# A change to a kernel

A Trainium2 kernel in Tile for eight cores. Each change is traced through the code before it is run; then its result is given, and at the end why.

## The inputs

From the reference program:

~~~python
kernel_name = 'mk_xattn_seq_d2_seqx_r2_ca45b9'
~~~

The reference program's inputs, by name, type and shape, before any split over the cores:

~~~text
x: bfloat16 [8, 512, 512]
ctx_1024: bfloat16 [8, 512, 512]
L0_xattn_Wq: bfloat16 [512, 512]
L0_xattn_Wk: bfloat16 [512, 512]
L0_xattn_Wv: bfloat16 [512, 512]
L1_xattn_gq: bfloat16 [512]
L1_xattn_bq: bfloat16 [512]
L1_xattn_gkv: bfloat16 [512]
L1_xattn_bkv: bfloat16 [512]
L1_xattn_Wq: bfloat16 [512, 512]
L1_xattn_Wkv: bfloat16 [512, 1024]
L1_xattn_Wproj: bfloat16 [512, 512]
L1_xattn_bproj: bfloat16 [512]
L1_xattn_gm: bfloat16 [512]
L1_xattn_bm: bfloat16 [512]
L1_xattn_W1: bfloat16 [512, 2048]
L1_xattn_b1: bfloat16 [2048]
L1_xattn_W2: bfloat16 [2048, 512]
L1_xattn_b2: bfloat16 [512]
~~~

## The kernel

This version passes the check below.

~~~python
import concourse.bass as bass
from concourse import mybir
from concourse.libnrt import (
    PhysicalAddress,
    get_dma_mask_from_physical,
    logical_to_physical_core_id,
)
from concourse.masks import make_identity
BF = mybir.dt.bfloat16
F32 = mybir.dt.float32
I32 = mybir.dt.int32
ACT = mybir.ActivationFunctionType
ALU = mybir.AluOpType
P = 128
D = 512
HID = 2048
SCALE = 32.0 ** -0.5
EPS = 1e-5
GROUP = [list(range(8))]
def input_shard_spec():
    return {}
def kernel(tc, ins, outs):
    nc = tc.nc
    x, ctx = ins["x"], ins["ctx_1024"]
    w0 = [ins["L0_xattn_Wq"], ins["L0_xattn_Wk"], ins["L0_xattn_Wv"]]
    out = outs[0]
    pid = nc.sync.partition_id()
    hf = pid % 2
    g0 = pid // 2
    V, S, T, G = nc.vector, nc.scalar, nc.tensor, nc.gpsimd
    with (
        tc.sbuf_pool(name="const", bufs=1) as cp,
        tc.sbuf_pool(name="work", bufs=1) as wp,
        tc.psum_pool(name="ps_s", bufs=2) as ps_s,
        tc.psum_pool(name="ps_a", bufs=2) as ps_a,
        tc.psum_pool(name="ps_g", bufs=2) as ps_g,
    ):
        ctx0 = cp.tile([P, 4, D], BF, tag="A", name="ctx0")
        c0v = ctx[0].rearrange("(t p) d -> p t d", p=P)
        S.dma_start(ctx0[:, 0:2], c0v[:, 0:2])
        S.dma_start(ctx0[:, 2:4], c0v[:, 2:4])
        vecs = cp.tile([40, P], BF, name="vecs")
        order = ["gkv", "bkv", "gq", "bq", "gm", "bm", "b1"]
        for i, n in enumerate(order):
            v = ins["L1_xattn_" + n]
            r = v.shape[0] // P
            S.dma_start(vecs[4 * i:4 * i + r, :], v.rearrange("(r p) -> r p", p=P))
        S.preload_act_table_set("natural_log_exp_and_others")
        w0t = cp.tile([P, 3, D], BF, name="w0t")
        x0h = cp.tile([P, 2, D], BF, name="x0h")
        for i in (1, 0):
            nc.sync.dma_start(w0t[:, i, :], w0[i][bass.ds(g0 * P, P), :])
        nc.sync.dma_start(x0h[:], x[0, bass.ds(hf * 256, 256), :].rearrange("(t p) d -> p t d", p=P))
        nc.sync.dma_start(w0t[:, 2, :], w0[2][bass.ds(g0 * P, P), :])
        yc = cp.tile([P, 4, D], BF, tag="C", name="yc")
        nc.sync.dma_start(yc[:], ctx[bass.ds(pid, 1), :, :].rearrange("a (t p) d -> p (a t) d", p=P))
        wkv = cp.tile([P, 4, 2 * D], BF, name="wkv")
        nc.sync.dma_start(wkv[:], ins["L1_xattn_Wkv"].rearrange("(k p) c -> p k c", p=P))
        xo = cp.tile([P, 4, D], BF, name="xo")
        nc.sync.dma_start(xo[:], x[bass.ds(pid, 1), :, :].rearrange("a (t p) d -> p (a t) d", p=P))
        wq = cp.tile([P, 4, D], BF, name="wq")
        nc.sync.dma_start(wq[:], ins["L1_xattn_Wq"].rearrange("(k p) c -> p k c", p=P))
        wpr = cp.tile([P, 4, D], BF, name="wpr")
        nc.sync.dma_start(wpr[:], ins["L1_xattn_Wproj"].rearrange("(k p) c -> p k c", p=P))
        w1 = cp.tile([P, 4, HID], BF, name="w1")
        nc.sync.dma_start(w1[:], ins["L1_xattn_W1"].rearrange("(k p) c -> p k c", p=P))
        w2 = cp.tile([P, 16, D], BF, name="w2")
        nc.sync.dma_start(w2[:], ins["L1_xattn_W2"].rearrange("(k p) c -> p k c", p=P))
        ident = cp.tile([P, P], BF, name="ident")
        make_identity(nc, ident[:])
        bprb = cp.tile([P, D], BF, name="bprb")
        G.dma_start(bprb[:], ins["L1_xattn_bproj"][None, :].to_broadcast([P, D]))
        b2b = cp.tile([P, D], BF, name="b2b")
        G.dma_start(b2b[:], ins["L1_xattn_b2"][None, :].to_broadcast([P, D]))
        epsc = cp.tile([P, 1], F32, name="epsc")
        V.memset(epsc[:], EPS)
        v0 = cp.tile([P, 4, 4, 33], BF, name="v0")
        V.memset(v0[:, :, :, 32:33], 1.0)
        v1 = cp.tile([P, 4, 16, 33], BF, name="v1")
        V.memset(v1[:, :, :, 32:33], 1.0)
        cols = cp.tile([P, 40], F32, name="cols")
        def col(n, k):
            i = order.index(n) * 4 + k
            return cols[:, i:i + 1]
        def transposes(pt, src, nt, k):
            for t in range(nt):
                T.transpose(pt[:, t, :], src[:, t, k * P:(k + 1) * P], ident[:])
        class Unit:
            def __init__(self, kT, qT, vaug, hbase, dst, oT, nm):
                self.kT, self.qT, self.vaug, self.hbase, self.dst, self.oT, self.nm = kT, qT, vaug, hbase, dst, oT, nm
                self.pbs = {}
                self.av = None
            def scores(self, hp, kp):
                s = ps_s.tile([P, 2, 2, 256], F32, tag="s", name="s" + self.nm)
                for k2 in range(2):
                    kc = kp * 2 + k2
                    for j in range(2):
                        r = 32 * (hp * 2 + j)
                        T.matmul(s[:, j, k2, :], self.kT[r:r + 32, kc * P:(kc + 1) * P], self.qT[r:r + 32, :],
                                 start=True, stop=True, tile_position=(r, 0))
                pb = wp.tile([P, 2, 2, 256], BF, tag="p", name="p" + self.nm, bufs=6)
                S.activation(pb[:], s[:], ACT.Exp, scale=SCALE)
                self.pbs[hp, kp] = pb
            def values(self, hp):
                if self.av is None:
                    self.av = ps_a.tile([P, 2, 4, 33], F32, tag="av", name="av" + self.nm)
                for j in range(2):
                    h = hp * 2 + j
                    for qc in range(2):
                        for kc in range(4):
                            T.matmul(self.av[:, qc, h, :], self.pbs[hp, kc // 2][:, j, kc % 2, qc * P:(qc + 1) * P],
                                     self.vaug[:, kc, self.hbase + h, :], start=kc == 0, stop=kc == 3)
            def normalize(self):
                av = self.av
                rs = wp.tile([P, 2, 4, 1], F32, tag="rs", name="rs" + self.nm, bufs=2)
                V.reciprocal(rs[:], av[:, :, :, 32:33])
                V.tensor_tensor(self.dst.rearrange("p q (h d) -> p q h d", d=32), av[:, :, :, 0:32],
                                rs[:].to_broadcast([P, 2, 4, 32]), ALU.mult)
            def to_oT(self):
                pt = ps_a.tile([P, 2, P], BF, tag="av", name="pto")
                transposes(pt, self.dst, 2, 0)
                V.tensor_copy(self.oT, pt[:].rearrange("p t q -> p (t q)"))
        def ln_stats(srcs, newton):
            n = len(srcs)
            st = wp.tile([P, n, 6], F32, tag="lnst%d" % n, name="st", bufs=2)
            mv = wp.tile([P, n, 2], F32, tag="lnmv%d" % n, name="mv", bufs=2)
            rstd = wp.tile([P, n], F32, tag="lnrs%d" % n, name="rstd", bufs=2)
            for t in range(n):
                V.bn_stats(st[:, t, :], srcs[t])
                V.bn_aggr(mv[:, t, :], st[:, t, :])
            if newton:
                va = wp.tile([P, n], F32, tag="lnva", name="va")
                V.tensor_scalar(va[:], mv[:, :, 1], EPS, None, ALU.add)
                sh = wp.tile([P, n], I32, tag="lnsh", name="sh")
                V.tensor_scalar(sh[:], va[:].bitcast(I32), 1, None, ALU.logical_shift_right)
                yv = wp.tile([P, n], F32, tag="lny", name="yv")
                V.tensor_scalar(yv[:].bitcast(I32), sh[:], -1.0, float(0x5F3759DF), ALU.mult, ALU.add)
                for it in range(3):
                    t1 = wp.tile([P, n], F32, tag="lnt1", name="t1", bufs=2)
                    V.tensor_tensor(t1[:], yv[:], yv[:], ALU.mult)
                    t2 = wp.tile([P, n], F32, tag="lnt2", name="t2", bufs=2)
                    V.scalar_tensor_tensor(t2[:], t1[:], -0.5, va[:], ALU.mult, ALU.mult)
                    ynew = rstd if it == 2 else wp.tile([P, n], F32, tag="lnyn", name="ynew", bufs=2)
                    V.scalar_tensor_tensor(ynew[:], t2[:], 1.5, yv[:], ALU.add, ALU.mult)
                    yv = ynew
            else:
                lv = wp.tile([P, n], F32, tag="lnlv", name="lv", bufs=2)
                S.activation(lv[:], mv[:, :, 1], ACT.Ln, bias=epsc[:])
                S.activation(rstd[:], lv[:], ACT.Exp, scale=-0.5)
            return mv, rstd
        def ln_apply(dst, src, mv, rstd, t):
            V.tensor_scalar(dst, src, mv[:, t, 0:1], rstd[:, t:t + 1], ALU.subtract, ALU.mult)
        def to_features(k2, dst, src, half, gname, bname, nm):
            pt = ps_g.tile([P, 2, 2, P], BF, tag="g", name="ptf" + nm)
            for kk in range(2):
                for t in range(2):
                    k = 2 * k2 + kk
                    T.transpose(pt[:, kk, t, :], src[:, 2 * half + t, k * P:(k + 1) * P], ident[:])
            for kk in range(2):
                k = 2 * k2 + kk
                V.tensor_scalar(dst[:, k, :], pt[:, kk].rearrange("p t q -> p (t q)"), col(gname, k),
                                col(bname, k), ALU.mult, ALU.add)
        manual = tc.manual_schedule(engines={mybir.EngineType.PE})
        manual.__enter__()
        ctx0T = cp.tile([P, 4, D], BF, tag="B", name="ctx0T")
        for k in range(4):
            pt = ps_g.tile([P, 4, P], BF, tag="g", name="pt")
            transposes(pt, ctx0, 4, k)
            (V.tensor_copy if k % 2 == 0 else S.copy)(ctx0T[:, k, :], pt[:].rearrange("p t q -> p (t q)"))
        w0T = cp.tile([P, 3, 4, P], BF, name="w0T")
        def w0_transpose(i, eng):
            pt = ps_g.tile([P, 4, P], BF, tag="g", name="ptw")
            for k in range(4):
                T.transpose(pt[:, k, :], w0t[:, i, k * P:(k + 1) * P], ident[:])
            eng(w0T[:, i], pt[:])
        w0_transpose(1, S.copy)
        w0_transpose(0, V.tensor_copy)
        x0T = cp.tile([P, 4, 256], BF, name="x0T")
        kT0 = cp.tile([P, D], BF, name="kT0")
        pk = ps_g.tile([P, D], F32, tag="g", name="pk")
        for k in range(4):
            T.matmul(pk[:], w0T[:, 1, k, :], ctx0T[:, k, :], start=k == 0, stop=k == 3)
        S.copy(kT0[:], pk[:])
        for k2 in range(2):
            pt = ps_g.tile([P, 2, 2, P], BF, tag="g", name="ptx")
            for kk in range(2):
                for t in range(2):
                    T.transpose(pt[:, kk, t, :], x0h[:, t, (2 * k2 + kk) * P:(2 * k2 + kk + 1) * P], ident[:])
            V.tensor_copy(x0T[:, 2 * k2:2 * k2 + 2, :], pt[:].rearrange("p k t q -> p k (t q)"))
        qT0 = cp.tile([P, 256], BF, name="qT0")
        pq = ps_g.tile([P, 256], F32, tag="g", name="pq")
        for k in range(4):
            T.matmul(pq[:], w0T[:, 0, k, :], x0T[:, k, :], start=k == 0, stop=k == 3)
        V.tensor_copy(qT0[:], pq[:])
        att = cp.tile([P, 2, P], BF, name="att")
        u0 = Unit(kT0, qT0, v0, 0, att[:], None, "0")
        u0.scores(0, 0)
        u0.scores(0, 1)
        w0_transpose(2, V.tensor_copy)
        pv = ps_g.tile([P, 4, P], F32, tag="g", name="pv")
        for kc in range(4):
            for k in range(4):
                T.matmul(pv[:, kc, :], ctx0T[:, k, kc * P:(kc + 1) * P], w0T[:, 2, k, :], start=k == 0, stop=k == 3)
        V.tensor_copy(v0[:, :, :, 0:32], pv[:].rearrange("p c (h d) -> p c h d", d=32))
        u0.scores(1, 0)
        u0.scores(1, 1)
        u0.values(0)
        u0.values(1)
        u0.normalize()
        attA = cp.tile([P, 8, 256], BF, name="attA")
        with tc.collective(replica_groups=GROUP, shared_outs=[attA[:]], sems=1) as cc:
            (recv,) = cc.sems
            inc = cc.remote_dma_broadcast_einops(attA[:], att[:].rearrange("p a b -> p (a b)"), remote_sem=recv,
                                                 repeat="R p f -> S p R f")
            cc.wait_inc(recv, inc, acquire=[attA[:]])
        pcol = ps_g.tile([P, 40], BF, tag="g", name="pcol")
        T.transpose(pcol[:], vecs[:], ident[:40, :40])
        V.tensor_copy(cols[:], pcol[:])
        yn = cp.tile([P, 4, D], BF, tag="Dd", name="yn")
        mv, rstd = ln_stats([yc[:, t, :] for t in range(4)], False)
        for t in range(4):
            ln_apply(yn[:, t, :], yc[:, t, :], mv, rstd, t)
        ynT = cp.tile([P, 4, D], BF, name="ynT")
        for k in range(4):
            pt = ps_g.tile([P, 4, P], BF, tag="g", name="pty")
            transposes(pt, yn, 4, k)
            V.tensor_scalar(ynT[:, k, :], pt[:].rearrange("p t q -> p (t q)"), col("gkv", k), col("bkv", k),
                            ALU.mult, ALU.add)
        kT = cp.tile([P, 4, D], BF, name="kT")
        def keys(g):
            pk1 = ps_g.tile([P, D], F32, tag="g", name="pk1")
            for k in range(4):
                T.matmul(pk1[:], wkv[:, k, g * P:(g + 1) * P], ynT[:, k, :], start=k == 0, stop=k == 3)
            V.tensor_copy(kT[:, g, :], pk1[:])
        def vals(g):
            pv1 = ps_g.tile([P, 4, P], F32, tag="g", name="pv1")
            for kc in range(4):
                for k in range(4):
                    T.matmul(pv1[:, kc, :], ynT[:, k, kc * P:(kc + 1) * P], wkv[:, k, D + g * P:D + (g + 1) * P],
                             start=k == 0, stop=k == 3)
            V.tensor_copy(v1[:, :, 4 * g:4 * g + 4, 0:32], pv1[:].rearrange("p c (h d) -> p c h d", d=32))
        for g in range(3):
            keys(g)
            vals(g)
        x1 = cp.tile([P, 4, D], BF, name="x1")
        xn = cp.tile([P, 4, D], BF, name="xn")
        xqT = cp.tile([P, 2, 4, 256], BF, name="xqT")
        qT = cp.tile([P, 2, 4, 256], BF, name="qT")
        av5 = attA[:].rearrange("p (g h) (q d) -> p g h q d", h=2, q=2)
        for half in range(2):
            for q in range(2):
                t = 2 * half + q
                V.tensor_tensor(x1[:, t, :].rearrange("p (g d) -> p g d", g=4),
                                xo[:, t, :].rearrange("p (g d) -> p g d", g=4),
                                av5[:, :, half, q, :], ALU.add)
            mv, rstd = ln_stats([x1[:, t, :] for t in (2 * half, 2 * half + 1)], False)
            for q in range(2):
                t = 2 * half + q
                ln_apply(xn[:, t, :], x1[:, t, :], mv, rstd, q)
        def queries(half, g):
            pq1 = ps_g.tile([P, 256], F32, tag="g", name="pq1")
            for k in range(4):
                T.matmul(pq1[:], wq[:, k, g * P:(g + 1) * P], xqT[:, half, k, :], start=k == 0, stop=k == 3)
            V.tensor_copy(qT[:, half, g, :], pq1[:])
        def q_features(half, k2):
            to_features(k2, xqT[:, half], xn, half, "gq", "bq", "q")
        o = cp.tile([P, 4, D], BF, tag="A", name="o")
        oT = cp.tile([P, 2, 4, 256], BF, name="oT")
        x1b = cp.tile([P, 4, D], BF, name="x1b")
        for t in range(4):
            G.tensor_tensor(x1b[:, t, :], x1[:, t, :], bprb[:], ALU.add)
        x2 = cp.tile([P, 4, D], BF, tag="Dd", name="x2")
        x2b = cp.tile([P, 4, D], BF, name="x2b")
        xm = cp.tile([P, 4, D], BF, tag="B", name="xm")
        xmT = cp.tile([P, 2, 4, 256], BF, name="xmT")
        h = cp.tile([P, 2, 16, 256], BF, name="h")
        y = cp.tile([P, 4, D], BF, tag="C", name="y")
        def proj(half, q):
            t = 2 * half + q
            pp = ps_g.tile([P, D], F32, tag="g", name="pp")
            for g in range(4):
                T.matmul(pp[:], oT[:, half, g, q * P:(q + 1) * P], wpr[:, g, :], start=g == 0, stop=g == 3)
            V.tensor_tensor(x2[:, t, :], pp[:], x1b[:, t, :], ALU.add)
            G.tensor_tensor(x2b[:, t, :], x2[:, t, :], b2b[:], ALU.add)
        def norm2(half):
            mv, rstd = ln_stats([x2[:, t, :] for t in (2 * half, 2 * half + 1)], half == 1)
            for q in range(2):
                t = 2 * half + q
                ln_apply(xm[:, t, :], x2[:, t, :], mv, rstd, q)
        def m_features(half, k2):
            to_features(k2, xmT[:, half], xm, half, "gm", "bm", "m")
        def mlp1(half, c):
            ph = ps_g.tile([P, 256], F32, tag="g", name="ph")
            for k in range(4):
                T.matmul(ph[:], w1[:, k, c * P:(c + 1) * P], xmT[:, half, k, :], start=k == 0, stop=k == 3)
            if half == 0:
                V.tensor_scalar(h[:, 0, c, :], ph[:], col("b1", c), None, ALU.add)
            else:
                S.activation(h[:, 1, c, :], ph[:], ACT.Gelu, bias=col("b1", c))
        def mlp2(half, q):
            t = 2 * half + q
            py = ps_g.tile([P, D], F32, tag="g", name="py")
            for c in range(16):
                T.matmul(py[:], h[:, half, c, q * P:(q + 1) * P], w2[:, c, :], start=c == 0, stop=c == 15)
            V.tensor_tensor(y[:, t, :], py[:], x2b[:, t, :], ALU.add)
        q_features(0, 0)
        q_features(0, 1)
        queries(0, 0)
        fill = {}
        def at(step, f, *a):
            fill.setdefault(step, []).append((f, a))
        at(0, queries, 0, 1)
        at(1, queries, 0, 2)
        at(2, keys, 3)
        at(3, vals, 3)
        at(4, queries, 0, 3)
        at(6, q_features, 1, 0)
        at(7, q_features, 1, 1)
        for g in range(4):
            at(8 + g, queries, 1, g)
        at(19, proj, 0, 0)
        at(20, proj, 0, 1)
        at(20, norm2, 0)
        at(24, m_features, 0, 0)
        at(24, m_features, 0, 1)
        for c in range(8):
            at(25 + c, mlp1, 0, c)
        units = []
        for half in range(2):
            for g in range(4):
                units.append(Unit(kT[:, g, :], qT[:, half, g, :], v1, 4 * g,
                                  o[:, 2 * half:2 * half + 2, g * P:(g + 1) * P], oT[:, half, g, :], "1"))
        for step in range(36):
            u, r = divmod(step, 4)
            hp, kp = divmod(r, 2)
            if u < 8:
                units[u].scores(hp, kp)
            if step >= 3 and step % 2 == 1:
                pu, pr = divmod(step - 3, 4)
                if pu < 8:
                    units[pu].values(pr // 2)
                    if pr // 2:
                        units[pu].normalize()
            if step >= 6 and (step - 6) % 4 == 0:
                pu = (step - 6) // 4
                if pu < 8:
                    units[pu].to_oT()
            for f, a in fill.get(step, []):
                f(*a)
        units[7].to_oT()
        for c in range(8, 16):
            mlp1(0, c)
        for c4 in range(4):
            S.activation(h[:, 0, 4 * c4:4 * c4 + 4, :], h[:, 0, 4 * c4:4 * c4 + 4, :], ACT.Gelu)
        proj(1, 0)
        proj(1, 1)
        norm2(1)
        mlp2(0, 0)
        mlp2(0, 1)
        m_features(1, 0)
        m_features(1, 1)
        for c in range(16):
            mlp1(1, c)
        mlp2(1, 0)
        mlp2(1, 1)
        manual.__exit__(None, None, None)
        yA = cp.tile([P, 4, 8, D], BF, name="yA")
        G.memset(yA[:], 0.0)
        with tc.collective(replica_groups=GROUP, shared_outs=[yA[:]], sems=4) as cc:
            for arm in tc.SwitchCoreId([mybir.EngineType.Pool, mybir.EngineType.SP], n=128):
                lg = arm.logical
                rank = lg % 8
                if rank:
                    root = logical_to_physical_core_id(lg - rank, arm.node_id_4, trn_type="TRN2")
                    pa = PhysicalAddress.from_phys(root, node_id=arm.node_id_4)
                    mask = get_dma_mask_from_physical(arm.pa.phys, root)
                    for t in range(4):
                        cc.remote_dma(yA[:, t, rank, :], y[:, t, :], remote_sem=cc.sems[t], pid=pa.pnc,
                                      routing_id=pa.rid, dma_engine_mask=mask)
                else:
                    cc.wait_entry_barrier(synchronizes=[yA[:]])
                    for t in range(4):
                        inc = 0
                        for r in range(1, 8):
                            src = logical_to_physical_core_id(lg + r, arm.node_id_4, trn_type="TRN2")
                            inc += bin(get_dma_mask_from_physical(src, arm.pa.phys)).count("1")
                        nc.sync.dma_start(out[0, t * P:(t + 1) * P, :], y[:, t, :])
                        cc.wait_inc(cc.sems[t], inc, acquire=[yA[:, t]])
                        nc.sync.dma_start(out[1:8, t * P:(t + 1) * P, :].rearrange("r p d -> p r d"), yA[:, t, 1:8])
~~~

## The check

Each version is built for the chip and then run in the instruction-level simulator with its race detector on. The run must end, and the outputs must be finite and agree with the reference within bounds. A version can fail by a data race, a semaphore race, a deadlock, NaN or inf, wrong values, a read of memory that it has not written, or a refusal by the build. The simulator fills memory that was never written with NaN and refuses most reads of bytes that still belong to an earlier tile. Tile gives a tile its slot at its first write; tiles of one tag take their slots in the order in which the code first writes them, while other ready work may be reordered; a deadlock over slots is found when the kernel is built. The race detector takes semaphore waits and drains, with what follows from them, as order. Queue order serves between TensorE's matmuls and transposes, except in the row-tile case below; on another engine it does not order a compute instruction's write after an earlier compute instruction's read, whatever the distance. It also counts as data races, when nothing orders them, two engines on one PSUM bank and 32-partition quadrant, reads included; two matmuls from different row tiles of one tiling mode into one bank and quadrant; and two Pool instructions in which different Q7 cores both read or both write the same 16 partitions, the cores being counted from each operand's start partition. A wait on an engine's compute instruction covers its earlier compute instructions. Most reads of SBUF or PSUM bytes last written under another tensor's name are refused, padding included.

## Change 1, to the kernel above

~~~diff
--- before.py
+++ after.py
@@ -31,7 +31,7 @@
     with (
         tc.sbuf_pool(name="const", bufs=1) as cp,
         tc.sbuf_pool(name="work", bufs=1) as wp,
-        tc.psum_pool(name="ps_s", bufs=2) as ps_s,
+        tc.psum_pool(name="ps_s", bufs=1) as ps_s,
         tc.psum_pool(name="ps_a", bufs=2) as ps_a,
         tc.psum_pool(name="ps_g", bufs=2) as ps_g,
     ):
@@ -39,12 +39,6 @@
         c0v = ctx[0].rearrange("(t p) d -> p t d", p=P)
         S.dma_start(ctx0[:, 0:2], c0v[:, 0:2])
         S.dma_start(ctx0[:, 2:4], c0v[:, 2:4])
-        vecs = cp.tile([40, P], BF, name="vecs")
-        order = ["gkv", "bkv", "gq", "bq", "gm", "bm", "b1"]
-        for i, n in enumerate(order):
-            v = ins["L1_xattn_" + n]
-            r = v.shape[0] // P
-            S.dma_start(vecs[4 * i:4 * i + r, :], v.rearrange("(r p) -> r p", p=P))
         S.preload_act_table_set("natural_log_exp_and_others")
         w0t = cp.tile([P, 3, D], BF, name="w0t")
         x0h = cp.tile([P, 2, D], BF, name="x0h")
@@ -63,11 +57,15 @@
         wpr = cp.tile([P, 4, D], BF, name="wpr")
         nc.sync.dma_start(wpr[:], ins["L1_xattn_Wproj"].rearrange("(k p) c -> p k c", p=P))
         w1 = cp.tile([P, 4, HID], BF, name="w1")
-        nc.sync.dma_start(w1[:], ins["L1_xattn_W1"].rearrange("(k p) c -> p k c", p=P))
         w2 = cp.tile([P, 16, D], BF, name="w2")
-        nc.sync.dma_start(w2[:], ins["L1_xattn_W2"].rearrange("(k p) c -> p k c", p=P))
         ident = cp.tile([P, P], BF, name="ident")
         make_identity(nc, ident[:])
+        vecs = cp.tile([40, P], BF, name="vecs")
+        order = ["gkv", "bkv", "gq", "bq", "gm", "bm", "b1"]
+        for i, n in enumerate(order):
+            v = ins["L1_xattn_" + n]
+            r = v.shape[0] // P
+            G.dma_start(vecs[4 * i:4 * i + r, :], v.rearrange("(r p) -> r p", p=P))
         bprb = cp.tile([P, D], BF, name="bprb")
         G.dma_start(bprb[:], ins["L1_xattn_bproj"][None, :].to_broadcast([P, D]))
         b2b = cp.tile([P, D], BF, name="b2b")
@@ -85,30 +83,30 @@
         def transposes(pt, src, nt, k):
             for t in range(nt):
                 T.transpose(pt[:, t, :], src[:, t, k * P:(k + 1) * P], ident[:])
+        s_all = ps_s.tile([P, 4, 2, 256], F32, name="s_all")
         class Unit:
+            par = 0
             def __init__(self, kT, qT, vaug, hbase, dst, oT, nm):
                 self.kT, self.qT, self.vaug, self.hbase, self.dst, self.oT, self.nm = kT, qT, vaug, hbase, dst, oT, nm
                 self.pbs = {}
                 self.av = None
-            def scores(self, hp, kp):
-                s = ps_s.tile([P, 2, 2, 256], F32, tag="s", name="s" + self.nm)
-                for k2 in range(2):
-                    kc = kp * 2 + k2
-                    for j in range(2):
-                        r = 32 * (hp * 2 + j)
-                        T.matmul(s[:, j, k2, :], self.kT[r:r + 32, kc * P:(kc + 1) * P], self.qT[r:r + 32, :],
-                                 start=True, stop=True, tile_position=(r, 0))
-                pb = wp.tile([P, 2, 2, 256], BF, tag="p", name="p" + self.nm, bufs=6)
-                S.activation(pb[:], s[:], ACT.Exp, scale=SCALE)
-                self.pbs[hp, kp] = pb
+            def scores(self, kc):
+                s = s_all[:, :, Unit.par, :]
+                Unit.par ^= 1
+                for j in range(4):
+                    r = 32 * j
+                    T.matmul(s[:, j, :], self.kT[r:r + 32, kc * P:(kc + 1) * P], self.qT[r:r + 32, :],
+                             start=True, stop=True, tile_position=(r, 0))
+                pb = wp.tile([P, 4, 256], BF, tag="p", name="p" + self.nm, bufs=8)
+                S.activation(pb[:], s, ACT.Exp, scale=SCALE)
+                self.pbs[kc] = pb
             def values(self, hp):
                 if self.av is None:
                     self.av = ps_a.tile([P, 2, 4, 33], F32, tag="av", name="av" + self.nm)
-                for j in range(2):
-                    h = hp * 2 + j
+                for h in (2 * hp, 2 * hp + 1):
                     for qc in range(2):
                         for kc in range(4):
-                            T.matmul(self.av[:, qc, h, :], self.pbs[hp, kc // 2][:, j, kc % 2, qc * P:(qc + 1) * P],
+                            T.matmul(self.av[:, qc, h, :], self.pbs[kc][:, h, qc * P:(qc + 1) * P],
                                      self.vaug[:, kc, self.hbase + h, :], start=kc == 0, stop=kc == 3)
             def normalize(self):
                 av = self.av
@@ -120,17 +118,23 @@
                 pt = ps_a.tile([P, 2, P], BF, tag="av", name="pto")
                 transposes(pt, self.dst, 2, 0)
                 V.tensor_copy(self.oT, pt[:].rearrange("p t q -> p (t q)"))
-        def ln_stats(srcs, newton):
-            n = len(srcs)
-            st = wp.tile([P, n, 6], F32, tag="lnst%d" % n, name="st", bufs=2)
-            mv = wp.tile([P, n, 2], F32, tag="lnmv%d" % n, name="mv", bufs=2)
-            rstd = wp.tile([P, n], F32, tag="lnrs%d" % n, name="rstd", bufs=2)
-            for t in range(n):
-                V.bn_stats(st[:, t, :], srcs[t])
-                V.bn_aggr(mv[:, t, :], st[:, t, :])
-            if newton:
+        class Norm:
+            def __init__(self, n):
+                self.n = n
+                self.st = wp.tile([P, n, 6], F32, tag="lnst%d" % n, name="st", bufs=2)
+                self.mv = wp.tile([P, n, 2], F32, tag="lnmv%d" % n, name="mv", bufs=2)
+                self.rstd = wp.tile([P, n], F32, tag="lnrs%d" % n, name="rstd", bufs=2)
+            def stats(self, i, src):
+                V.bn_stats(self.st[:, i, :], src)
+                V.bn_aggr(self.mv[:, i, :], self.st[:, i, :])
+            def finish_act(self):
+                lv = wp.tile([P, self.n], F32, tag="lnlv", name="lv", bufs=2)
+                S.activation(lv[:], self.mv[:, :, 1], ACT.Ln, bias=epsc[:])
+                S.activation(self.rstd[:], lv[:], ACT.Exp, scale=-0.5)
+            def finish_newton(self):
+                n = self.n
                 va = wp.tile([P, n], F32, tag="lnva", name="va")
-                V.tensor_scalar(va[:], mv[:, :, 1], EPS, None, ALU.add)
+                V.tensor_scalar(va[:], self.mv[:, :, 1], EPS, None, ALU.add)
                 sh = wp.tile([P, n], I32, tag="lnsh", name="sh")
                 V.tensor_scalar(sh[:], va[:].bitcast(I32), 1, None, ALU.logical_shift_right)
                 yv = wp.tile([P, n], F32, tag="lny", name="yv")
@@ -140,17 +144,22 @@
                     V.tensor_tensor(t1[:], yv[:], yv[:], ALU.mult)
                     t2 = wp.tile([P, n], F32, tag="lnt2", name="t2", bufs=2)
                     V.scalar_tensor_tensor(t2[:], t1[:], -0.5, va[:], ALU.mult, ALU.mult)
-                    ynew = rstd if it == 2 else wp.tile([P, n], F32, tag="lnyn", name="ynew", bufs=2)
+                    ynew = self.rstd if it == 2 else wp.tile([P, n], F32, tag="lnyn", name="ynew", bufs=2)
                     V.scalar_tensor_tensor(ynew[:], t2[:], 1.5, yv[:], ALU.add, ALU.mult)
                     yv = ynew
+            def apply(self, i, dst, src):
+                V.tensor_scalar(dst, src, self.mv[:, i, 0:1], self.rstd[:, i:i + 1], ALU.subtract, ALU.mult)
+            def shift(self):
+                self.nb = wp.tile([P, self.n], F32, tag="lnnb", name="nb", bufs=2)
+                V.scalar_tensor_tensor(self.nb[:], self.mv[:, :, 0], -1.0, self.rstd[:], ALU.mult, ALU.mult)
+            def apply_act(self, i, dst, src):
+                S.activation(dst, src, ACT.Identity, scale=self.rstd[:, i:i + 1], bias=self.nb[:, i:i + 1])
+        def scale_shift(eng, dst, src, gname, bname, k):
+            if eng is V:
+                V.tensor_scalar(dst, src, col(gname, k), col(bname, k), ALU.mult, ALU.add)
             else:
-                lv = wp.tile([P, n], F32, tag="lnlv", name="lv", bufs=2)
-                S.activation(lv[:], mv[:, :, 1], ACT.Ln, bias=epsc[:])
-                S.activation(rstd[:], lv[:], ACT.Exp, scale=-0.5)
-            return mv, rstd
-        def ln_apply(dst, src, mv, rstd, t):
-            V.tensor_scalar(dst, src, mv[:, t, 0:1], rstd[:, t:t + 1], ALU.subtract, ALU.mult)
-        def to_features(k2, dst, src, half, gname, bname, nm):
+                S.activation(dst, src, ACT.Identity, scale=col(gname, k), bias=col(bname, k))
+        def to_features(k2, dst, src, half, gname, bname, nm, engs):
             pt = ps_g.tile([P, 2, 2, P], BF, tag="g", name="ptf" + nm)
             for kk in range(2):
                 for t in range(2):
@@ -158,9 +167,9 @@
                     T.transpose(pt[:, kk, t, :], src[:, 2 * half + t, k * P:(k + 1) * P], ident[:])
             for kk in range(2):
                 k = 2 * k2 + kk
-                V.tensor_scalar(dst[:, k, :], pt[:, kk].rearrange("p t q -> p (t q)"), col(gname, k),
-                                col(bname, k), ALU.mult, ALU.add)
-        manual = tc.manual_schedule(engines={mybir.EngineType.PE})
+                scale_shift(engs[kk], dst[:, k, :], pt[:, kk].rearrange("p t q -> p (t q)"), gname, bname, k)
+        ET = mybir.EngineType
+        manual = tc.manual_schedule(engines={ET.PE, ET.DVE, ET.Activation})
         manual.__enter__()
         ctx0T = cp.tile([P, 4, D], BF, tag="B", name="ctx0T")
         for k in range(4):
@@ -194,16 +203,26 @@
         V.tensor_copy(qT0[:], pq[:])
         att = cp.tile([P, 2, P], BF, name="att")
         u0 = Unit(kT0, qT0, v0, 0, att[:], None, "0")
-        u0.scores(0, 0)
-        u0.scores(0, 1)
+        nkv = Norm(4)
+        u0.scores(0)
+        nkv.stats(0, yc[:, 0, :])
+        u0.scores(1)
         w0_transpose(2, V.tensor_copy)
+        nkv.stats(1, yc[:, 1, :])
         pv = ps_g.tile([P, 4, P], F32, tag="g", name="pv")
         for kc in range(4):
             for k in range(4):
                 T.matmul(pv[:, kc, :], ctx0T[:, k, kc * P:(kc + 1) * P], w0T[:, 2, k, :], start=k == 0, stop=k == 3)
         V.tensor_copy(v0[:, :, :, 0:32], pv[:].rearrange("p c (h d) -> p c h d", d=32))
-        u0.scores(1, 0)
-        u0.scores(1, 1)
+        u0.scores(2)
+        u0.scores(3)
+        nkv.stats(2, yc[:, 2, :])
+        nkv.stats(3, yc[:, 3, :])
+        nkv.finish_act()
+        nkv.shift()
+        pcol = ps_g.tile([P, 40], BF, tag="g", name="pcol")
+        T.transpose(pcol[:], vecs[:], ident[:40, :40])
+        V.tensor_copy(cols[:], pcol[:])
         u0.values(0)
         u0.values(1)
         u0.normalize()
@@ -213,61 +232,67 @@
             inc = cc.remote_dma_broadcast_einops(attA[:], att[:].rearrange("p a b -> p (a b)"), remote_sem=recv,
                                                  repeat="R p f -> S p R f")
             cc.wait_inc(recv, inc, acquire=[attA[:]])
-        pcol = ps_g.tile([P, 40], BF, tag="g", name="pcol")
-        T.transpose(pcol[:], vecs[:], ident[:40, :40])
-        V.tensor_copy(cols[:], pcol[:])
         yn = cp.tile([P, 4, D], BF, tag="Dd", name="yn")
-        mv, rstd = ln_stats([yc[:, t, :] for t in range(4)], False)
         for t in range(4):
-            ln_apply(yn[:, t, :], yc[:, t, :], mv, rstd, t)
+            if t % 2:
+                nkv.apply(t, yn[:, t, :], yc[:, t, :])
+            else:
+                nkv.apply_act(t, yn[:, t, :], yc[:, t, :])
         ynT = cp.tile([P, 4, D], BF, name="ynT")
         for k in range(4):
             pt = ps_g.tile([P, 4, P], BF, tag="g", name="pty")
             transposes(pt, yn, 4, k)
-            V.tensor_scalar(ynT[:, k, :], pt[:].rearrange("p t q -> p (t q)"), col("gkv", k), col("bkv", k),
-                            ALU.mult, ALU.add)
+            scale_shift((V, S)[k % 2], ynT[:, k, :], pt[:].rearrange("p t q -> p (t q)"), "gkv", "bkv", k)
         kT = cp.tile([P, 4, D], BF, name="kT")
-        def keys(g):
+        def keys(g, eng):
             pk1 = ps_g.tile([P, D], F32, tag="g", name="pk1")
             for k in range(4):
                 T.matmul(pk1[:], wkv[:, k, g * P:(g + 1) * P], ynT[:, k, :], start=k == 0, stop=k == 3)
-            V.tensor_copy(kT[:, g, :], pk1[:])
-        def vals(g):
+            eng(kT[:, g, :], pk1[:])
+        def vals(g, eng):
             pv1 = ps_g.tile([P, 4, P], F32, tag="g", name="pv1")
             for kc in range(4):
                 for k in range(4):
                     T.matmul(pv1[:, kc, :], ynT[:, k, kc * P:(kc + 1) * P], wkv[:, k, D + g * P:D + (g + 1) * P],
                              start=k == 0, stop=k == 3)
-            V.tensor_copy(v1[:, :, 4 * g:4 * g + 4, 0:32], pv1[:].rearrange("p c (h d) -> p c h d", d=32))
+            eng(v1[:, :, 4 * g:4 * g + 4, 0:32], pv1[:].rearrange("p c (h d) -> p c h d", d=32))
         for g in range(3):
-            keys(g)
-            vals(g)
+            keys(g, S.copy)
+            vals(g, S.copy)
         x1 = cp.tile([P, 4, D], BF, name="x1")
         xn = cp.tile([P, 4, D], BF, name="xn")
         xqT = cp.tile([P, 2, 4, 256], BF, name="xqT")
         qT = cp.tile([P, 2, 4, 256], BF, name="qT")
         av5 = attA[:].rearrange("p (g h) (q d) -> p g h q d", h=2, q=2)
-        for half in range(2):
+        def residual(half):
+            n = Norm(2)
             for q in range(2):
                 t = 2 * half + q
                 V.tensor_tensor(x1[:, t, :].rearrange("p (g d) -> p g d", g=4),
                                 xo[:, t, :].rearrange("p (g d) -> p g d", g=4),
                                 av5[:, :, half, q, :], ALU.add)
-            mv, rstd = ln_stats([x1[:, t, :] for t in (2 * half, 2 * half + 1)], False)
-            for q in range(2):
-                t = 2 * half + q
-                ln_apply(xn[:, t, :], x1[:, t, :], mv, rstd, q)
+                n.stats(q, x1[:, t, :])
+            n.finish_act()
+            return n
         def queries(half, g):
             pq1 = ps_g.tile([P, 256], F32, tag="g", name="pq1")
             for k in range(4):
                 T.matmul(pq1[:], wq[:, k, g * P:(g + 1) * P], xqT[:, half, k, :], start=k == 0, stop=k == 3)
             V.tensor_copy(qT[:, half, g, :], pq1[:])
-        def q_features(half, k2):
-            to_features(k2, xqT[:, half], xn, half, "gq", "bq", "q")
+        def q_features(half, k2, engs):
+            to_features(k2, xqT[:, half], xn, half, "gq", "bq", "q", engs)
+        nq = residual(0)
+        nq.apply(0, xn[:, 0, :], x1[:, 0, :])
+        nq.shift()
+        nq.apply_act(1, xn[:, 1, :], x1[:, 1, :])
+        V.tensor_copy(w1[0:1, 0, 0:1], x1[0:1, 1, 0:1])
+        V.tensor_copy(w2[0:1, 0, 0:1], x1[0:1, 1, 0:1])
+        nc.sync.dma_start(w1[:], ins["L1_xattn_W1"].rearrange("(k p) c -> p k c", p=P))
+        nc.sync.dma_start(w2[:], ins["L1_xattn_W2"].rearrange("(k p) c -> p k c", p=P))
         o = cp.tile([P, 4, D], BF, tag="A", name="o")
         oT = cp.tile([P, 2, 4, 256], BF, name="oT")
         x1b = cp.tile([P, 4, D], BF, name="x1b")
-        for t in range(4):
+        for t in range(2):
             G.tensor_tensor(x1b[:, t, :], x1[:, t, :], bprb[:], ALU.add)
         x2 = cp.tile([P, 4, D], BF, tag="Dd", name="x2")
         x2b = cp.tile([P, 4, D], BF, name="x2b")
@@ -282,13 +307,8 @@
                 T.matmul(pp[:], oT[:, half, g, q * P:(q + 1) * P], wpr[:, g, :], start=g == 0, stop=g == 3)
             V.tensor_tensor(x2[:, t, :], pp[:], x1b[:, t, :], ALU.add)
             G.tensor_tensor(x2b[:, t, :], x2[:, t, :], b2b[:], ALU.add)
-        def norm2(half):
-            mv, rstd = ln_stats([x2[:, t, :] for t in (2 * half, 2 * half + 1)], half == 1)
-            for q in range(2):
-                t = 2 * half + q
-                ln_apply(xm[:, t, :], x2[:, t, :], mv, rstd, q)
         def m_features(half, k2):
-            to_features(k2, xmT[:, half], xm, half, "gm", "bm", "m")
+            to_features(k2, xmT[:, half], xm, half, "gm", "bm", "m", (V, V))
         def mlp1(half, c):
             ph = ps_g.tile([P, 256], F32, tag="g", name="ph")
             for k in range(4):
@@ -297,64 +317,90 @@
                 V.tensor_scalar(h[:, 0, c, :], ph[:], col("b1", c), None, ALU.add)
             else:
                 S.activation(h[:, 1, c, :], ph[:], ACT.Gelu, bias=col("b1", c))
-        def mlp2(half, q):
+        def mlp2(half, q, c0=0, c1=D):
             t = 2 * half + q
             py = ps_g.tile([P, D], F32, tag="g", name="py")
             for c in range(16):
-                T.matmul(py[:], h[:, half, c, q * P:(q + 1) * P], w2[:, c, :], start=c == 0, stop=c == 15)
-            V.tensor_tensor(y[:, t, :], py[:], x2b[:, t, :], ALU.add)
-        q_features(0, 0)
-        q_features(0, 1)
+                T.matmul(py[:, c0:c1], h[:, half, c, q * P:(q + 1) * P], w2[:, c, c0:c1], start=c == 0, stop=c == 15)
+            V.tensor_tensor(y[:, t, c0:c1], py[:, c0:c1], x2b[:, t, c0:c1], ALU.add)
+        q_features(0, 0, (V, S))
+        q_features(0, 1, (V, S))
         queries(0, 0)
         fill = {}
+        norms = {}
         def at(step, f, *a):
             fill.setdefault(step, []).append((f, a))
+        def norm_q1():
+            n = residual(1)
+            n.apply(0, xn[:, 2, :], x1[:, 2, :])
+            n.apply(1, xn[:, 3, :], x1[:, 3, :])
+            for t in range(2, 4):
+                G.tensor_tensor(x1b[:, t, :], x1[:, t, :], bprb[:], ALU.add)
+        def norm2_stats(half):
+            norms[half] = n = Norm(2)
+            for q in range(2):
+                n.stats(q, x2[:, 2 * half + q, :])
+        def norm2_apply(half, newton):
+            n = norms[half]
+            if newton:
+                n.finish_newton()
+            else:
+                n.finish_act()
+            for q in range(2):
+                n.apply(q, xm[:, 2 * half + q, :], x2[:, 2 * half + q, :])
         at(0, queries, 0, 1)
-        at(1, queries, 0, 2)
-        at(2, keys, 3)
-        at(3, vals, 3)
-        at(4, queries, 0, 3)
-        at(6, q_features, 1, 0)
-        at(7, q_features, 1, 1)
+        at(1, keys, 3, V.tensor_copy)
+        at(2, queries, 0, 2)
+        at(3, queries, 0, 3)
+        at(3, norm_q1)
+        at(4, vals, 3, V.tensor_copy)
+        at(7, q_features, 1, 0, (V, V))
+        at(8, q_features, 1, 1, (V, V))
         for g in range(4):
-            at(8 + g, queries, 1, g)
-        at(19, proj, 0, 0)
-        at(20, proj, 0, 1)
-        at(20, norm2, 0)
-        at(24, m_features, 0, 0)
-        at(24, m_features, 0, 1)
-        for c in range(8):
-            at(25 + c, mlp1, 0, c)
+            at(9 + g, queries, 1, g)
+        at(20, proj, 0, 0)
+        at(21, proj, 0, 1)
+        at(21, norm2_stats, 0)
+        at(23, norm2_apply, 0, False)
+        at(25, m_features, 0, 0)
+        at(25, m_features, 0, 1)
+        for c in range(9):
+            at(min(26 + c, 32), mlp1, 0, c)
         units = []
         for half in range(2):
             for g in range(4):
                 units.append(Unit(kT[:, g, :], qT[:, half, g, :], v1, 4 * g,
                                   o[:, 2 * half:2 * half + 2, g * P:(g + 1) * P], oT[:, half, g, :], "1"))
-        for step in range(36):
+        for step in range(33):
             u, r = divmod(step, 4)
-            hp, kp = divmod(r, 2)
             if u < 8:
-                units[u].scores(hp, kp)
-            if step >= 3 and step % 2 == 1:
-                pu, pr = divmod(step - 3, 4)
-                if pu < 8:
-                    units[pu].values(pr // 2)
-                    if pr // 2:
-                        units[pu].normalize()
-            if step >= 6 and (step - 6) % 4 == 0:
-                pu = (step - 6) // 4
-                if pu < 8:
-                    units[pu].to_oT()
+                units[u].scores(r)
+            if r == 1 and 0 <= u - 1 < 8:
+                units[u - 1].values(0)
+            if r == 2 and 0 <= u - 1 < 8:
+                units[u - 1].values(1)
+                units[u - 1].normalize()
+            if r == 0 and 0 <= u - 2 < 8:
+                units[u - 2].to_oT()
             for f, a in fill.get(step, []):
                 f(*a)
-        units[7].to_oT()
-        for c in range(8, 16):
+        u = units[7]
+        u.values(0)
+        u.values(1)
+        u.normalize()
+        for c4 in range(2):
+            S.activation(h[:, 0, 4 * c4:4 * c4 + 4, :], h[:, 0, 4 * c4:4 * c4 + 4, :], ACT.Gelu)
+        for c in range(9, 13):
             mlp1(0, c)
-        for c4 in range(4):
-            S.activation(h[:, 0, 4 * c4:4 * c4 + 4, :], h[:, 0, 4 * c4:4 * c4 + 4, :], ACT.Gelu)
+        S.activation(h[:, 0, 8:12, :], h[:, 0, 8:12, :], ACT.Gelu)
+        u.to_oT()
         proj(1, 0)
         proj(1, 1)
-        norm2(1)
+        norm2_stats(1)
+        for c in range(13, 16):
+            mlp1(0, c)
+        S.activation(h[:, 0, 12:16, :], h[:, 0, 12:16, :], ACT.Gelu)
+        norm2_apply(1, True)
         mlp2(0, 0)
         mlp2(0, 1)
         m_features(1, 0)
@@ -362,28 +408,30 @@
         for c in range(16):
             mlp1(1, c)
         mlp2(1, 0)
-        mlp2(1, 1)
+        mlp2(1, 1, 0, 256)
+        mlp2(1, 1, 256, 512)
         manual.__exit__(None, None, None)
         yA = cp.tile([P, 4, 8, D], BF, name="yA")
-        G.memset(yA[:], 0.0)
-        with tc.collective(replica_groups=GROUP, shared_outs=[yA[:]], sems=4) as cc:
-            for arm in tc.SwitchCoreId([mybir.EngineType.Pool, mybir.EngineType.SP], n=128):
+        pieces = [(0, 0, D), (1, 0, D), (2, 0, D), (3, 0, 256), (3, 256, D)]
+        with tc.collective(replica_groups=GROUP, shared_outs=[yA[:]], sems=len(pieces)) as cc:
+            for arm in tc.SwitchCoreId([ET.Pool, ET.SP], n=128):
                 lg = arm.logical
                 rank = lg % 8
                 if rank:
                     root = logical_to_physical_core_id(lg - rank, arm.node_id_4, trn_type="TRN2")
                     pa = PhysicalAddress.from_phys(root, node_id=arm.node_id_4)
                     mask = get_dma_mask_from_physical(arm.pa.phys, root)
-                    for t in range(4):
-                        cc.remote_dma(yA[:, t, rank, :], y[:, t, :], remote_sem=cc.sems[t], pid=pa.pnc,
+                    for i, (t, a, b) in enumerate(pieces):
+                        cc.remote_dma(yA[:, t, rank, a:b], y[:, t, a:b], remote_sem=cc.sems[i], pid=pa.pnc,
                                       routing_id=pa.rid, dma_engine_mask=mask)
                 else:
                     cc.wait_entry_barrier(synchronizes=[yA[:]])
-                    for t in range(4):
-                        inc = 0
-                        for r in range(1, 8):
-                            src = logical_to_physical_core_id(lg + r, arm.node_id_4, trn_type="TRN2")
-                            inc += bin(get_dma_mask_from_physical(src, arm.pa.phys)).count("1")
-                        nc.sync.dma_start(out[0, t * P:(t + 1) * P, :], y[:, t, :])
-                        cc.wait_inc(cc.sems[t], inc, acquire=[yA[:, t]])
-                        nc.sync.dma_start(out[1:8, t * P:(t + 1) * P, :].rearrange("r p d -> p r d"), yA[:, t, 1:8])
+                    inc = 0
+                    for r in range(1, 8):
+                        src = logical_to_physical_core_id(lg + r, arm.node_id_4, trn_type="TRN2")
+                        inc += bin(get_dma_mask_from_physical(src, arm.pa.phys)).count("1")
+                    for i, (t, a, b) in enumerate(pieces):
+                        nc.sync.dma_start(out[0, t * P:(t + 1) * P, a:b], y[:, t, a:b])
+                        cc.wait_inc(cc.sems[i], inc, acquire=[yA[:, t, 1:8, a:b]])
+                        nc.sync.dma_start(out[1:8, t * P:(t + 1) * P, a:b].rearrange("r p d -> p r d"),
+                                          yA[:, t, 1:8, a:b])
~~~

### Trace

1. The diff in order.
   - `ps_s` goes from `bufs=2` to 1.
   - The `vecs` loads move from `S` to `G`.
   - The `w1` and `w2` loads move after one-element DVE writes.
   - `s_all` [P,4,2,256] F32 replaces the rotating `s`, and `pb` becomes [P,4,256] with 8 buffers.
   - `Norm` replaces `ln_stats`, and `scale_shift` may run on ACT.
   - DVE and Activation join the manual schedule.
   - `pcol` and the `yc` statistics move ahead of the collective.
   - `residual`, the fill table, the step loop and the tail are reordered.
   - `mlp2` can write half a row.
   - `G.memset(yA[:], 0.0)` is dropped, and there are 5 pieces and 5 semaphores.

2. PSUM space. `s_all` takes 4·2·256·4 = 8192 bytes, four banks. `ps_a` and `ps_g` take two each, so the total is 8. That fits.

3. Row tiles in `s_all`. `s = s_all[:, :, Unit.par, :]` has a `j` stride of 2 KiB, so `s[:, j, :]` lies wholly in bank j, at byte 0 or 1024. The row tile is `r = 32 * j`. Bank j is only ever written by row tile 32j, so two row tiles never share a bank. Each matmul has K=32 and is a complete `start=True, stop=True` group, so clearing the bank's bits loses no partial sum.

4. Does a score matmul for parity 1 meet the Exp of parity 0 in the same banks? Trip 0 writes the low halves and ACT reads them. Trip 1 writes the high halves of the same four banks, and trip 2 returns to the low halves. Tile tracks banks, not only bytes, within a tensor: any same-bank pair of two engines is serialized. Trip 1 therefore waits for the Exp of trip 0. Overlap is lost, but there is no collision.

5. `pb` slots. `u0` uses four. Unit u writes four at steps 4u to 4u+3, and its last read is `values(1)` at step 4u+6. Unit u+2 needs those slots at step 4u+8. Unit 1, at step 4, takes the slots left over from `u0`'s eight-deep window, and `u0` has finished. Unit 7's values come after the loop, with no later `pb`. No slot waits on a later instruction.

6. Indices. `self.pbs[kc][:, h, ...]` matches row `j = h`, and `vaug` uses `hbase + h`. `values(0)` covers heads 0 and 1, `values(1)` heads 2 and 3. Each `av` group closes before the next starts.

7. Fill order against its needs.
   - Unit 1 (step 4) needs `queries(0,1)`, done at step 0.
   - Unit 2 (step 8) has its query from step 2.
   - Unit 3 (step 12) has its query from step 3, keys from step 1 and values from step 4.
   - Unit 4 (step 16) needs `queries(1,0)`, done at step 9 after `q_features` at steps 7 and 8, which follow `norm_q1` at step 3.
   - `proj(0,0)` at step 20 follows `units[3].to_oT()` in that step, since the fill runs last.
   - `norm2_stats` is at 21, the apply at 23, the features at 25 and `mlp1` from 26.

   `min(26 + c, 32)` puts c = 0..5 at 26..31 and 6, 7, 8 at 32, the last trip of `range(33)`.

8. Tail. Gelu on columns 0:8 reads c = 0..7. Columns 9..12 follow, then Gelu on 8:12. Columns 13..15 precede Gelu on 12:16, and `mlp2(0, ...)` comes later. `units[6].to_oT()` runs at step 32 and unit 7's before `proj(1, 0)`. Each column gets exactly one Gelu.

9. Program order on three engines. Could a tile slot wait on something behind it? `lnst2`, `lnmv2` and `lnrs2` have two buffers and four users. The third, `norm2_stats(0)` at step 21, needs `nq`, whose last read is `nq.apply_act(1, ...)` before the loop. The fourth needs `residual(1)`, finished at step 3. The two-slot `g` tiles are consumed right after each fill. `x2` on tag `Dd` follows `yn`, last read by the `pty` transposes. All releases precede their requests in code order, so no cycle appears.

10. Norm arithmetic. `nb` is mean · -1 · rstd, and `apply_act` gives x·rstd + nb, which equals (x − mean)·rstd. `finish_act` precedes `shift` in both uses. The per-partition F32 scale and bias are legal for ACTIVATE, and identity has a table entry in every set by the Trainium skill's ScalarE page.

11. Reads by two engines. `to_features` with `(V, S)` makes DVE read `pt[:, 0]` and ACT read `pt[:, 1]`, both in one 1 KiB tile in a single bank. The Trainium skill's PSUM page counts read against read by two engines on one bank and quadrant as a collision. Are the two reads ordered? They touch disjoint bytes, so an ordinary data dependence would not do it. The bank tracker does: it serializes any same-bank pair of two engines within a tensor, with no exception for reads. `ynT` alternates engines over separate tiles, so only `q_features(0, ...)` leans on this.

12. Moved loads. `order` is still defined before `col` is called. `vecs` rows 4i to 4i+r fill 40 partitions, b1 taking 24..39. `w1` and `w2` get one element from `x1[0:1, 1, 0:1]`, written by `residual(0)`, and the DMA then overwrites the whole tile. That write-after-write is a tracked dependence. `mlp1` and `mlp2` read afterwards.

13. `S.copy` into `v1[:, :, 4g:4g+4, 0:32]` reads PSUM and writes SBUF with three free dimensions, c, h and d. ACT reaches both memories, and the ones column at 32 is untouched.

14. SBUF. `pb` grows by 4 KiB. In KiB: `yA` 32, `w1`, `w2` and `h` 48, `pb` 16, ten 4 KiB feature tiles 40, the remaining tiles near 60, with about 2 for statistics. That is about 198 against 208, so space remains.

15. Without the memset, who writes `yA`? On the root, ranks 1 to 7 write `yA[:, t, rank, a:b]`, and the root reads only `yA[:, t, 1:8, a:b]`. `acquire` names exactly that range. Slot 0 is never read. Piece 3 covers columns 0:256 and piece 4 covers 256:512, so nothing is missed. `attA` likewise has no local write before its collective. The entry barrier and `shared_outs=[yA[:]]` still stand.

16. Semaphores. Each piece has its own, with `inc` summed over seven senders' mask bits. That count depends on the masks, not the width, and the slowest dimension is still 128 partitions. No increment of another piece can meet a wait. The internal handling of the collective is not printed.

17. Weighing. No certain fault appears. The riskiest accesses are the paired DVE and ACT reads of one bank in `to_features`, closed by bank-level serialization of every two-engine pair, and after them the unwritten `yA`, closed by the exact `acquire=[yA[:, t, 1:8, a:b]]`. A data race in the bank is the main alternative. The forecast is that the version passes.

Verdict before the run: it passes the check (chance of passing: 77 in 100).

### Result

The version passed the check.

## Why change 1 passed

A near version read memory that it had not written, or went out of bounds:

~~~text
concourse.bass_interp.WorkerFailure: Worker process crashed during simulation: 1 (exit code 1), 2 (exit code 1), 3 (exit code 1), 4 (exit code 1), 5 (exit code 1), 6 (exit code 1), 7 (exit code 1), 8 (exit code 1)
Worker 1 raised RuntimeError: Attempt to read data for sbuf tensor x1_438 (id: 44) accessed memory that's uninitialized
(The other workers' errors are in this exception's `raised`, and on stderr.)
~~~

From that version to this one:

~~~diff
--- before.py
+++ after.py
@@ -293,5 +293,5 @@
         oT = cp.tile([P, 2, 4, 256], BF, name="oT")
         x1b = cp.tile([P, 4, D], BF, name="x1b")
-        for t in range(4):
+        for t in range(2):
             G.tensor_tensor(x1b[:, t, :], x1[:, t, :], bprb[:], ALU.add)
         x2 = cp.tile([P, 4, D], BF, tag="Dd", name="x2")
@@ -335,4 +335,6 @@
             n.apply(0, xn[:, 2, :], x1[:, 2, :])
             n.apply(1, xn[:, 3, :], x1[:, 3, :])
+            for t in range(2, 4):
+                G.tensor_tensor(x1b[:, t, :], x1[:, t, :], bprb[:], ALU.add)
         def norm2_stats(half):
             norms[half] = n = Norm(2)
@@ -364,5 +366,5 @@
         at(25, m_features, 0, 1)
         for c in range(9):
-            at(26 + c, mlp1, 0, c)
+            at(min(26 + c, 32), mlp1, 0, c)
         units = []
         for half in range(2):
~~~

The place where the near version broke is the split residual. Before change 1 one loop over both halves wrote all of `x1` before `for t in range(4)` built `x1b`. Now only `nq = residual(0)` runs there, writing `x1[:, 0]` and `x1[:, 1]`. `x1[:, 2]` and `x1[:, 3]` are written by `residual(1)` inside `norm_q1`, called from `at(3, norm_q1)` in the step loop.

The near version kept `range(4)` at the early place, so the Pool adds for t = 2 and 3 came in code before any write of those rows. Tile derives dependences from accesses in traced order, so a later write cannot feed an earlier read. The message names `x1_438` as uninitialized, which fits exactly these two adds; it does not print the instruction.

This version adds t = 0, 1 early and puts `for t in range(2, 4)` after `residual(1)` in `norm_q1`. The consumers follow: `proj(0, 0)` and `proj(0, 1)` at steps 20 and 21 read rows 0 and 1, and `proj(1, 0)` and `proj(1, 1)` after the loop read rows 2 and 3. The third differing line mends a second fault, which the message does not report: `at(26 + c, mlp1, 0, c)` put c = 7 and 8 at steps 33 and 34, which `range(33)` never reaches, so Gelu would have read `h[:, 0, 7]` and `h[:, 0, 8]` unwritten. The deciding rule is the check's: no read of unwritten bytes. The order comes from the code.

On a chip. No chip run of this version is shown, and a pass in the simulator leaves that open.

The trace in hindsight. The forecast was right. Step 7 came nearest: it places `norm_q1` at step 3, but follows it only to `q_features`. No step asked who writes `x1[:, 2]` and `x1[:, 3]` before the `x1b` adds, though the diff splits that loop, so the riskiest read stayed unexamined. The recounts hold: 8 PSUM banks, values(1) at step 4u+6, about 198 KiB.

The pass settles in the simulator the two-engine bank accesses of steps 4 (a matmul write against an ACT read) and 11 (two reads) and the dropped memset of step 15. Step 16 rested partly on the collective's unprinted handling; its pass settles those counts for this run. Step 17 ranked the bank reads as riskiest; the near run shows a break at `x1`.

To carry over. When a change moves half of a buffer's writes into a function called later, list every reader of that buffer, on every engine, and check that each reader of the moved half is traced after the call.
